# A change to a kernel

A Trainium2 kernel in raw Bass. Each change is traced through the code before it is run; then its result is given, and at the end why.

## The inputs

From the reference program:

~~~python
kernel_name = 'mk_conv_preact_d2_conv_nhwc256_r4_504b0c'
~~~

The reference program's inputs, by name, type and shape:

~~~text
x: float32 [32, 32, 32, 64]
L0_conv_q: float32 [2, 16]
L0_conv_Wk: float32 [64, 32]
L0_conv_Wv: float32 [64, 32]
L0_conv_Wmlp: float32 [32, 4]
L0_conv_alpha: float32 []
L0_conv_We: float32 [4, 3, 3, 64, 64]
L0_conv_be: float32 [4, 64]
L1_conv_Wr: float32 [64, 16]
L1_conv_br: float32 [16]
L1_conv_gamma: float32 [16]
L1_conv_beta: float32 [16]
L1_conv_mean: float32 [16]
L1_conv_var: float32 [16]
L1_conv_Ws: float32 [16, 144]
L1_conv_bs: float32 [144]
L1_conv_Wi: float32 [64, 64]
L1_conv_bi: float32 [64]
~~~

## The kernel

This version passes the check below. Parts that the changes do not touch are left out, as marked.

~~~python
from contextlib import ExitStack
import numpy as np
import concourse.bass as bass
from concourse import mybir
F32 = mybir.dt.float32
F32R = mybir.dt.float32r
BF16 = mybir.dt.bfloat16
ALU = mybir.AluOpType
ACT = mybir.ActivationFunctionType
AX = mybir.AxisListType
B, H, W, C = 32, 32, 32, 64
S = H * W
NP = B // 2
GP = NP // 2
QP = GP // 2
HW = S // 2
PW = W + 2
PS = PW * PW
K = 4
HEADS, DH = 2, 16
D = HEADS * DH
STEPS = 3
PHASES = 2 * STEPS
QUADS = PHASES * QP
LAST = PHASES - 2
TEMP = 1.5
TAPS = 9
# ... lines 28 to 35 left out
T = S // 128
CH = 4
BF16_ONE = 0x3F80
def att_uses():
    uses = [(0, ("gn", 0)), (0, ("scores", 0)), (1, ("values", 0)), (0, ("logits", 0))]
    def attention_map(q):
        return [(0, ("map", q, 0)), (1, ("map", q, 1))]
    uses += attention_map(0)
    uses += [(0, ("permute", 0))] + [(1, ("turn", 13)), (1, ("turn", 14)), (1, ("turn", 15)), (0, ("gn", 2))]
    uses += attention_map(1) + [(1, ("gn", 3))] + attention_map(2) + attention_map(3) + [(0, ("scores", 1)), (1, ("values", 1))]
    uses += [(0, ("logits", 1))] + attention_map(4)
    for p in range(1, PHASES - 1):
        if p == 1:
            uses += [(0, ("permute", 1))]
        uses += [(0, ("scores", p + 1)), (1, ("values", p + 1))] + attention_map(QP * p + 1)
        uses += [(0, ("logits", p + 1))] + attention_map(QP * p + 2) + attention_map(QP * p + 3)
        uses += [(0, ("permute", p + 1))] + attention_map(QP * p + 4)
    for j in range(1, QP):
# ... lines 54 to 60 stand in the diff
ROW = 3 * C
ROW_AT = (1, 0, 2)
class Use:
    def __init__(self, *key):
        at = [k for _, k in ATT_USES].index(key)
        self.unit = ATT_USES[at][0]
        self.before = sum(u == self.unit for u, _ in ATT_USES[:at])
# ... lines 68 to 70 left out
        self.eng, self.sem, self.base, self.n = eng, sem, 0, 0
# ... lines 72 to 81 left out
CUT = H // 2 + 1
SMALL = (4 + K) * D + 29 + K
# ... lines 84 to 89 left out
def chunk(c):
    return slice(c, GP, 2) if c < 2 else slice(CH * c, CH * c + CH)
ORDER = (0, 5, 1, 6, 2, 7, 3, 8, 4)
# ... lines 93 to 95 left out
def build(nc, A, out):
    ctx = ExitStack()
    with ctx:
        def sb(name, shape, dt=F32):
            return ctx.enter_context(nc.sbuf_tensor(name, shape, dt))
        def sem(name):
            return ctx.enter_context(nc.semaphore(name))
        xin = sb("xin", [128, NP, S])
        x = sb("x", [128, NP, S])
        experts = sb("experts", [128, K, 4 * ROW])
        comb = sb("comb", [128, 2, 2, 4 * ROW])
        xpad = sb("xpad", [128, 4, PW, PW])
# ... lines 108 to 110 left out
        sum_sel = cmp[:, :, :, :, :].rearrange("p a i e j -> p (a i e j)")[:, 0:(TAPS + 1) * 32].rearrange("p (t c) -> p t c", c=32)
        wse = sb("wse", [RR, TAPS, 128], F32R)
        row_sums = sb("row_sums", [128, 2, 2, H // 2, PW])
# ... lines 114 to 132 left out
        small = sb("small", [128, SMALL])
        wide = sb("wide", [128, 2 * 128 + 2 * C])
        def packed(tile, first, n):
            return tile[:, first:first + n]
# ... lines 137 to 139 left out
        be_s, earlier, rpar, below, alpha, bi_s = (
            packed(small, (4 + K) * D + first, n) for first, n in ((0, K), (K, K * K), (20, 5), (25, 2), (27, 1), (28, 1)))
        earlier = earlier.rearrange("p (a b) -> p a b", a=K)
# ... lines 143 to 151 left out
        stats = sb("stats", [128, NP, 2, 6])
# ... lines 153 to 168 left out
        stage = x[:, 0:3, :].rearrange("p a b -> p (a b)")
# ... lines 170 to 173 left out
        conv = ctx.enter_context(nc.psum_tensor("conv", [128, 2, S], F32))
        att = ctx.enter_context(nc.psum_tensor("att", [128, 2, S], F32))
# ... lines 176 to 216 left out
        comb_added = [sem("comb_added_a"), sem("comb_added_b")]
        conv_full = sem("conv_full")
        conv_emptied = sem("conv_emptied")
# ... lines 220 to 227 left out
        sums_ready = sem("sums_ready")
        differences_ready = sem("differences_ready")
        middle_full = sem("middle_full")
        middle_copied = sem("middle_copied")
        middle_read = sem("middle_read")
        scale_ready = sem("scale_ready")
        rounded = sem("rounded")
        reduced = sem("reduced")
        short_emptied = sem("short_emptied")
        edge_cleared = sem("edge_cleared")
# ... lines 238 to 243 stand in the diff
        misc_full = sem("misc_full")
        misc_free = sem("misc_free")
        xn_ready = sem("xn_ready")
        xi_ready = sem("xi_ready")
        r_ready = sem("r_ready")
        rhi_ready = sem("rhi_ready")
        rhi_copied = [sem("rhi_copied0"), sem("rhi_copied1")]
# ... lines 251 to 271 left out
        def sum_of(n, h):
            first = 64 * (n ^ h)
            return slice(first, first + 64), slice(n * HW, (n + 1) * HW)
        def img(ap):
            return ap.rearrange("p (a b) -> p a b", a=H)
        def inner(q, n):
            return xpad[:, 2 * (q % 2) + n, 1:H + 1, 1:W + 1]
        own = (slice(0, 64), slice(64, 128))
        def halves():
            return ((h, slice(h * HW, (h + 1) * HW)) for h in range(2))
        def slot(q, n):
            return (q // QP % 2) * GP + q % QP + QP * n
        def sections(q, h):
            return 2 * q + h + 1
        def final_parts(q, h):
            return 2 * (sections(q, h) - 2 * QP * LAST - 2 * sum(s < q for s in SHORT_FINAL))
# ... lines 288 to 299 stand in the diff
            return slice(first, first + C)
# ... lines 301 to 306 stand in the diff
            return sum(hurried(k) for k in range(q + 1))
        def added(q):
            return (K - 1) * (2 + min(q, GATHER_FROM - 1) + 1) + max(0, q - GATHER_FROM + 1)
        def modulated(eng, q):
            for n in range(2):
                use = Use("map", q, n)
                eng.wait_ge(att_free[use.unit], use.freed)
        CONSTS = [
            (experts[:, :, 0:TAPS * C], A["We"].rearrange("p (k t) -> p k t", k=K)),
# ... lines 316 to 326 left out
        def _(eng):
# ... lines 328 to 333 left out
            eng.dma_start(wide[:, :], A["c_wide"]).then_inc(wide_in, 16)
# ... lines 335 to 341 left out
            for n in range(GP):
                eng.wait_ge(turn_full, FIRST.index(n) + 1)
                load_pair(GP + n, n)
            def write_forms():
                eng.wait_ge(forms_ready, 4)
                table = forms[:, :, :].rearrange("k p c -> p k c")
                eng.dma_start(table[:, :, 4 * ROW:7 * ROW], experts[0:C, :, 0:3 * ROW]).then_inc(forms_out, 16)
                eng.dma_start(table[:, :, ROW:4 * ROW], experts[0:C, :, ROW:4 * ROW]).then_inc(forms_out, 16)
                eng.dma_start(table[:, :, 0:ROW], minus_forms[0:C, :, :]).then_inc(forms_out, 16)
            def chosen_of(q):
                p, j = divmod(q, QP)
# ... lines 353 to 356 left out
            def gather(q):
                at = iter(chosen_of(q))
                first, size = (0, 4 * ROW) if q in SHORT else (4 * ROW, TAPS * C)
                for n in range(2):
                    if q == GATHER_FROM:
                        for m in range(2):
                            eng.wait_ge(comb_added[m], added(q - 1))
                    else:
                        eng.wait_ge(comb_added[n], added(q - 1))
                    for m in range(2):
                        for r in range(TOP):
                            eng.dma_start(chosen[own[m], n, r, 0:size],
                                          forms[bass.ds(next(at), 1), :, first:first + size].rearrange("k p c -> (k p) c")).then_inc(gathered[n], 16)
# ... lines 370 to 373 left out
            eng.wait_ge(residual_added, residuals(QP * LAST + 2))
# ... lines 375 to 400 left out
        def _(eng):
# ... lines 402 to 404 left out
            def turn(k):
# ... lines 406 to 418 left out
                for t in range(T):
                    if k < GP:
                        for m in range(2):
                            last = nc.tensor.matmul(unit[own[m], 128 * t:128 * t + 128], ximg[k][:, m, t, :], ident[:, :],
                                                    start=True, stop=True)
                    else:
                        last = nc.tensor.transpose(unit[:, 128 * t:128 * t + 128], xpix[k % GP][:, t, :], ident[:, :])
                last.then_inc(full, 1)
            def group_average(c, pairs, n, averaged, value):
                if c == 1:
                    to, full = conv[:, 1, HW:HW + 2 * n], second_averaged
                    eng.wait_ge(turn_emptied, GP)
                else:
                    use = Use("gn", c)
                    claim(use)
                    to, full = att[:, use.unit, 0:2 * n], att_full[use.unit]
                eng.wait_ge(averaged, value)
                nc.tensor.matmul(to, pair_avg[:, :], mv[:, pairs, :], start=True, stop=True).then_inc(full, 1)
            def attend(p, name, weights):
# ... lines 438 to 445 left out
                for h, cols in halves():
                    for n in range(2):
                        if p > 1 and h == 1 and n == 1:
                            emptied(eng, QP * (p - 1) - 1, 1)
                        for i in range(QP):
                            last = nc.tensor.matmul(att[32 * i:32 * i + 32, use.unit, cols], weights[:, n, :],
                                                    x[:, (p % 2) * GP + 2 * i + n, cols], start=(n == 0), stop=(n == 1))
                last.then_inc(att_full[use.unit], 1)
            def first_attend(n):
# ... lines 455 to 459 left out
                for use, weights in zip(uses, (sw_first, uw_first)):
                    for h, cols in halves():
                        for i in range(QP):
                            last = nc.tensor.matmul(att[32 * i:32 * i + 32, use.unit, cols], weights[:, 2 * i + n, :],
                                                    xin[:, 2 * i + n, cols], start=(n == 0), stop=(n == 1))
                    if n == 1:
                        last.then_inc(att_full[use.unit], 1)
                if n == 1:
                    eng.wait_ge(nmr_ready, 2)
                    eng.wait_ge(turn_emptied, GP)
                    for m in range(2):
                        for i in range(QP):
                            last = nc.tensor.matmul(conv[32 * i:32 * i + 32, 1, 2 * HW - 1:2 * HW], uw[:, m, :],
                                                    nmr[:, 2 * i + m:2 * i + m + 1], start=(m == 0), stop=(m == 1))
                    last.then_inc(shift_full, 1)
            def first_map():
# ... lines 476 to 479 left out
                for h, cols in halves():
                    for m in range(2):
                        for n in range(2):
                            last = nc.tensor.matmul(att[own[m], uses[n].unit, cols], first_sel[own[n], m, :],
                                                    attn[own[n], cols], start=True, stop=True)
                            if h == 1 and m == 1:
                                last.then_inc(att_full[uses[n].unit], 1)
            def logits(p):
                use = Use("logits", p)
                claim(use)
                eng.wait_ge(gated_ready, p + 1)
                nc.tensor.matmul(att[:, use.unit, 0:GP * K], same_image[:, :], zt[:, :],
                                 start=True, stop=True).then_inc(att_full[use.unit], 1)
            def attention_map(q):
                uses = [Use("map", q, n) for n in range(2)]
                for use in uses:
                    claim(use)
                eng.wait_ge(parts_ready, q // QP + 1)
                for h, cols in halves():
                    for m in range(2):
                        for n in range(2):
                            last = nc.tensor.matmul(att[own[m], uses[n].unit, cols], map_sel[own[n], q % QP, m, :],
                                                    parts[own[n], cols], start=True, stop=True)
                            if h == 1 and m == 1:
                                last.then_inc(att_full[uses[n].unit], 1)
            def permute(p):
# ... lines 506 to 508 left out
                for n, rows, to in ((0, 0, 0), (1, 0, 1), (1, 1, 0), (0, 1, 1)):
                    last = nc.tensor.matmul(att[own[to], use.unit, HW * rows:HW * rows + QP * K],
                                            ident[own[rows], own[rows]],
                                            pack[own[rows], p % 2, QP * n:QP * n + QP, :], start=True, stop=True)
                last.then_inc(att_full[use.unit], 1)
            def project(k, s, m):
# ... lines 515 to 517 left out
                for h, cols in halves():
                    last = nc.tensor.matmul(att[own[h], 1, cols], wr[:, :], xn[s][:, cols], start=True, stop=True)
                last.then_inc(misc_full, 1)
            def project_xi(k, s, m):
# ... lines 522 to 524 left out
                for n in range(2):
                    for h, cols in halves():
                        rows, bank = sum_of(n, h)
                        for upper in range(2):
                            last = nc.tensor.matmul(att[rows.start + 32 * upper:rows.start + 32 * upper + 32, 1, bank],
                                                    wi[own[n], 64 * n + 32 * upper:64 * n + 32 * upper + 32],
                                                    xn[s][own[n], cols], start=True, stop=True)
                last.then_inc(misc_full, 1)
            def beside(p, j, h, t):
# ... lines 534 to 557 left out
                elif p < PHASES - 1:
# ... lines 559 to 563 left out
                    elif at == (0, 1, 2):
                        attention_map(q + 1)
                    elif at == (1, 0, 1):
                        logits(p + 1)
                    elif at in ((1, 0, 5), (2, 0, 3), (3, 1, 2)):
                        attention_map(q + 1)
                    elif at == (3, 0, 5):
                        permute(p + 1)
                else:
                    if at == (1, 0, 3):
                        attention_map(q + 1)
                    elif at == (3, 0, 6):
                        eng.wait_ge(att_free[1], sum(u == 1 for u, _ in ATT_USES))
                        project(0, 0, 0)
                    elif at == (3, 1, 2):
                        project_xi(0, 0, 1)
            def beside_short(p, j, at):
                q = QP * p + j
                if j == 0 and at == (0, 0):
                    if p == 1:
                        permute(1)
                    if p < PHASES - 1:
                        attend(p + 1, "scores", sw)
                        attend(p + 1, "values", uw)
                elif at == ((1, 0) if j == 0 else (0, 1)):
                    attention_map(q + 1)
                elif p == PHASES - 1 and j == 2 and at == (3, 0):
                    group_average(4, slice(0, GP), GP, late_mv_ready, GP)
            def convolve_short(p, j):
                q, w = QP * p + j, SHORT.index(QP * p + j)
                odd = [xpad[:, 2 * (q % 2) + n, 1:H + 1:2, :] for n in range(2)]
                even = [xpad[:, 2 * (q % 2) + n, 0:H:2, :] for n in range(2)]
                stages = ((0, 3, [row_sums[:, 0, n, :, :] for n in range(2)]), (1, 0, [row_sums[:, 1, n, :, :] for n in range(2)]),
                          (0, 1, even), (1, 2, odd))
                for n in range(2):
                    eng.wait_ge(comb_added[n], added(q))
                for m, (h, form, rows_in) in enumerate(stages):
                    if m < 2:
                        emptied(eng, q - 1, h)
                        eng.wait_ge(sums_ready, 2 * w + m + 1)
                        if m and q < GATHER_FROM:
                            eng.wait_ge(minus_ready, 2 * (w + 1))
                    else:
                        eng.wait_ge(differences_ready, 2 * w + m - 1)
                        eng.wait_ge(middle_read if h else middle_copied, 2 * (w + 1))
                    for kw in range(3):
                        for n, rows, to in ((0, 0, 0), (1, 0, 1), (1, 1, 0), (0, 1, 1)):
                            last = nc.tensor.matmul(
                                conv[own[to], h, HW * rows:HW * rows + HW],
                                comb[own[rows], q % 2, n, form * ROW + kw * C:form * ROW + kw * C + C],
                                rows_in[n][own[rows], :, kw:kw + W], start=(kw == 0), stop=(kw == 2))
                        if kw == 2:
# ... lines 616 to 621 stand in the diff
                if before > 0:
                    emptied(eng, q - 1, h)
                if q == 0 and h == 1:
                    eng.wait_ge(turn_emptied, EARLY)
                if q - 2 in SHORT and h == 0:
                    eng.wait_ge(edge_cleared, SHORT.index(q - 2) + 1)
                if q == 0 and h == 0:
                    eng.wait_ge(first_rows, 2)
                elif q == 0 or h == 0:
                    modulated(eng, q)
                    for n in range(2):
                        eng.wait_ge(comb_added[n], added(q))
                for t in range(TAPS):
                    kh, kw = divmod(t, 3)
                    if q == 0 and h == 0 and kw == 0:
                        for n in range(2):
                            eng.wait_ge(comb_added[n], (K - 1) * (kh + 1))
                    for n, rows, to in ((0, 0, 0), (1, 0, 1), (1, 1, 0), (0, 1, 1)):
                        last = nc.tensor.matmul(
                            conv[own[to], h, HW * rows:HW * rows + HW], comb[own[rows], q % 2, n, tap(t)],
                            xpad[own[rows], 2 * (q % 2) + n, kh + 16 * h:kh + 16 * h + 16, kw:kw + W],
                            start=(t == 0), stop=(t == TAPS - 1))
                    if t == TAPS - 1:
                        last.then_inc(conv_full, 1)
# ... lines 646 to 656 left out
            turn(8)
            first_attend(1)
            turn(9)
            logits(0)
            first_map()
            for k in range(GP + 2, EARLY):
                turn(k)
# ... lines 664 to 669 stand in the diff
                    for h in range(2):
                        convolve(p, j, h)
            eng.wait_ge(final_emptied, FINAL_PARTS - 2)
            for n in range(2):
                eng.wait_ge(att_free[n], sum(u == n for u, _ in ATT_USES))
            def turn_back(k, m):
                eng.wait_ge(misc_free, m)
                eng.wait_ge(fin_ready, k + 1)
                cols = fin.rearrange("c (p t) -> c t p", t=T)
                for t in range(T):
                    last = nc.tensor.transpose(att[:, 1, 128 * t:128 * t + 128], cols[:, t, :], ident[:, :])
                last.then_inc(misc_full, 1)
            def expand(k, s, i):
                e = k * TAPS + i
                unit = (s * TAPS + i) % 2
# ... lines 685 to 687 left out
                for h, cols in halves():
                    if not (isinstance(k, int) and k == 0 and i < 2):
                        eng.wait_ge(prod_ready, 2 * (e - 2) + h + 1)
                    nc.tensor.matmul(conv[:, unit, cols], wse[:, ORDER[i], :], rstk[s][0:RR, cols],
                                     start=True, stop=True).then_inc(exp_full, 1)
            def add_up(k, r):
                if r == 0 and k > 0:
                    eng.wait_ge(sum_emptied, PARTS_OF_SUM * k)
                eng.wait_ge(prod_ready, 2 * (k * TAPS + ROUNDS[r][-1] + 1))
                for i in ROUNDS[r]:
                    t = ORDER[i]
                    for n in range(2):
                        for h, cols in halves():
                            rows, bank = sum_of(n, h)
                            own_rows = slice(64 * n, 64 * n + 64)
                            for upper in (range(2) if t == TAPS // 2 else [int(t > TAPS // 2)]):
                                q = slice(rows.start + 32 * upper, rows.start + 32 * upper + 32)
                                last = nc.tensor.matmul(att[q, 0, bank], sum_sel[own_rows, t + upper, :],
                                                        prod[i][own_rows, cols], start=(r == 0), stop=(r == len(ROUNDS) - 1))
                last.then_inc(sum_done, 1)
            def involve(k, s, first=False, last=False):
# ... lines 709 to 718 left out
                if not last:
# ... lines 720 to 752 left out
        def _(eng):
            eng.dma_start(ident[:, :], A["c_ident"]).then_inc(turn_consts_in, 16)
            eng.dma_start(small[:, :], A["c_small"]).then_inc(soon_consts_in, 16)
# ... lines 756 to 787 left out
            def begin_combine(q):
                p, j = divmod(q, QP)
                if q >= 2:
                    eng.wait_ge(conv_full, sections(q - 2, 1))
                if j == 0 and p < 2:
                    eng.wait_ge(route_step, ROUTE_STEPS * p + WSEL_STEP)
                elif j == 0:
# ... lines 795 to 797 left out
                if q in SHORT:
                    if q < GATHER_FROM:
                        eng.wait_ge(forms_ready, 3)
                    taps = [slice(0, 4 * ROW)]
                elif q == 0:
                    taps = [slice(ROW_AT[kh] * ROW, (ROW_AT[kh] + 1) * ROW) for kh in range(3)]
                else:
                    taps = [slice(0, TAPS * C)]
                for cols in taps:
                    for n in range(int(hurried(q)), 2):
                        if q >= GATHER_FROM:
                            eng.wait_ge(gathered[n], 64 * (q - GATHER_FROM + 1))
                            first, weight = chosen[:, n, 0, cols], top_weight[:, p % 2, j + QP * n, 0:1]
                        else:
                            first, weight = experts[:, 0, cols], wsel[:, p % 2, j + QP * n, 0:1]
                        nc.scalar.activation(comb[:, q % 2, n, cols], first, ACT.Identity, scale=weight).then_inc(comb_begun[n], 1)
            def empty_conv(q, h):
                p, j = divmod(q, QP)
                eng.wait_ge(conv_full, sections(q, h))
                if j == 0 and h == 0:
                    eng.wait_ge(bias_ready, p + 1)
                for n in range(2):
                    nc.scalar.activation(x[:, slot(q, n), h * HW:(h + 1) * HW], conv[:, h, n * HW:(n + 1) * HW],
                                         ACT.Identity, bias=bias[:, p % 2, n, j:j + 1]).then_inc(conv_emptied, 1)
            def copy_middle(q):
                p, j = divmod(q, QP)
                if j == 0:
# ... lines 825 to 834 stand in the diff
                    eng.wait_ge(scale_ready, p)
                    nc.scalar.activation(attn[:, :], attn[:, :], ACT.Copy, scale=soft[:, 6:7]).then_inc(attn_ready, 1)
                    eng.wait_ge(attn_ready, p + 1)
                    for m in range(2):
                        use = Use("map", QP * p - 1, m)
                        eng.wait_ge(att_full[use.unit], use.full)
                else:
                    eng.wait_ge(reduced, 2 * (p - 1) + n)
                nc.scalar.activation(parts[:, :], attn[:, :], ACT.Copy).then_inc(parts_ready if n == 2 else rounded, 1)
            def late_stats(q, n):
                k, before = slot(q, n), 2 * (q - QP * LAST) + n
                if q in SHORT:
# ... lines 847 to 849 left out
                part = stats[:, k, 0, 0:1]
# ... lines 851 to 856 left out
            def expanded_weights():
                late = Steps(eng, late_setup)
                eng.wait_ge(late_consts_in, 16 * len(LATE_CONSTS))
                late.then(nc.scalar.activation(
                    st_exp.rearrange("p (g j t) -> p g j t", g=G16, j=C // G16),
                    st_ws.rearrange("p (g t) -> p g t", g=G16).unsqueeze(2).to_broadcast([RR, G16, C // G16, TAPS]), ACT.Copy))
                for n in range(2):
                    late.then(nc.scalar.activation(st_bd[:, :, 64 * n:64 * n + 64], st_exp.rearrange("p (t c) -> p t c", t=TAPS),
# ... lines 865 to 902 left out
            for p in range(1, PHASES):
                for j in range(QP):
# ... lines 905 to 907 left out
                    if p < PHASES - 1 and j == 0:
                        exponentials(p + 1)
                    if q in SHORT:
                        copy_middle(q)
                    if p < PHASES - 1 and j == 1:
                        route_exp(p + 1)
                    if p < PHASES - 1 and j == 2:
                        round_attention(p + 1, 0)
# ... lines 916 to 923 stand in the diff
                            late_stats(q - 2, n)
                    if q == QP * (PHASES - 1) + 1:
                        expanded_weights()
            eng.wait_ge(nmr_ready, 5)
            eng.wait_ge(pads_zeroed, 4)
            def normalise2(k, s):
                nc.scalar.activation(xn[s], xin[:, k, :], ACT.Identity, bias=nmr[:, bass.ds(k, 1)],
                                     scale=rstd[:, bass.ds(k, 1)]).then_inc(xn_ready, 1)
            def empty_xi(s, m):
                eng.wait_ge(misc_full, m + 1)
                for n in range(2):
                    for h in range(2):
                        rows, bank = sum_of(n, h)
                        done = nc.scalar.activation(
                            xip[s][own[n], 1 + 16 * h:17 + 16 * h, 1:W + 1],
                            att[rows, 1, bank].rearrange("p (a b) -> p a b", b=W), ACT.Identity, bias=bi_s[rows, 0:1])
                done.then_inc(misc_free, 1)
            def empty_r(k, s, m):
# ... lines 942 to 944 left out
                for h, cols in halves():
                    done = nc.scalar.activation(r64[:, cols], att[own[h], 1, cols], ACT.Relu, bias=rsc[own[h], 3:4],
                                                scale=rsc[own[h], 1:2])
# ... lines 948 to 950 left out
            def empty_sum(k):
                eng.wait_ge(sum_done, len(ROUNDS) * (k + 1))
                for n in range(2):
                    for h, cols in halves():
                        rows, bank = sum_of(n, h)
                        nc.scalar.activation(fin[64 * n:64 * n + 64, cols], att[rows, 0, bank], ACT.Copy)\
# ... lines 957 to 963 left out
            def involve(k, s, first=False, last=False):
                m = 2 if first else 3 * k + 2
                if not last:
# ... lines 967 to 969 left out
                if not last:
                    empty_r(k + 1, 1 - s, m)
                    empty_xi(1 - s, m + 1)
                if not first:
                    empty_pix(k - 1, 1 - s, m if last else m + 2)
# ... lines 975 to 987 left out
            for n in range(2):
                rows, bank = sum_of(n, 1)
                nc.scalar.activation(fin[own[n], HW:S], att[rows, 0, bank], ACT.Copy).then_inc(last_copied, 1)
# ... lines 991 to 995 left out
        def _(eng):
# ... lines 997 to 1002 left out
            def group_norm(src, pairs, n, full, freed):
                avg = src.rearrange("p (k s) -> p k s", s=2)
                rows = mv[:, pairs, :]
# ... lines 1006 to 1117 left out
            def modulate(q, images=(0, 1)):
                if q >= 2:
                    eng.wait_ge(conv_full, sections(q - 2, 1))
                if q - 2 in SHORT:
                    v.memset(xpad[:, 2 * (q % 2):2 * (q % 2) + 2, 0, :], 0.0).then_inc(edge_cleared, 1)
                for n in images:
                    use = Use("map", q, n)
                    eng.wait_ge(att_full[use.unit], use.full)
                    v.scalar_tensor_tensor(inner(q, n), img(att[:, use.unit, :]), 1.0, img(x[:, slot(q, n), :]),
                                           ALU.add, ALU.mult).then_inc(att_free[use.unit], 1)
            def modulate_rows(q, lo, hi):
                for n in range(2):
# ... lines 1130 to 1133 left out
                    if hi == H:
# ... lines 1135 to 1137 left out
            def first_combine(kh):
                cols = slice(ROW_AT[kh] * ROW, (ROW_AT[kh] + 1) * ROW)
                for e in range(1, K):
                    for n in range(2):
                        if e == 1:
                            eng.wait_ge(comb_begun[n], kh + 1)
                        else:
                            eng.wait_ge(comb_added[n], (K - 1) * kh + e - 1)
                        v.scalar_tensor_tensor(comb[:, 0, n, cols], experts[:, e, cols], wsel[:, 0, QP * n, e:e + 1],
                                               comb[:, 0, n, cols], ALU.mult, ALU.add).then_inc(comb_added[n], 1)
            def sum_rows(q):
                w = SHORT.index(q)
                pads = xpad[:, 2 * (q % 2):2 * (q % 2) + 2, :, :]
                modulated(eng, q)
                if w:
# ... lines 1153 to 1162 stand in the diff
                    for n in range(2):
                        eng.wait_ge(comb_added[n], added(q))
# ... lines 1165 to 1185 stand in the diff
            def combine(q):
                p, j = divmod(q, QP)
                cols = slice(0, 4 * ROW if q in SHORT else TAPS * C)
                for e in range(1, K):
                    for n in range(2):
                        if e > 1:
                            eng.wait_ge(comb_added[n], (K - 1) * (2 + q) + e - 1)
                        else:
                            eng.wait_ge(comb_begun[n], 2 + q + 1)
                        v.scalar_tensor_tensor(comb[:, q % 2, n, cols], experts[:, e, cols], wsel[:, p % 2, j + QP * n, e:e + 1],
                                               comb[:, q % 2, n, cols], ALU.mult, ALU.add).then_inc(comb_added[n], 1)
            def combine_two(q):
                p, j = divmod(q, QP)
                cols = slice(0, 4 * ROW if q in SHORT else TAPS * C)
                def weight(n, r):
                    return top_weight[:, p % 2, j + QP * n, r:r + 1]
                if hurried(q):
                    eng.wait_ge(conv_full, sections(q - 2, 1))
                    eng.wait_ge(gathered[0], 64 * (q - GATHER_FROM + 1))
                    v.tensor_scalar(comb[:, q % 2, 0, cols], chosen[:, 0, 0, cols], weight(0, 0), None, ALU.mult)\
                        .then_inc(own_begun, 1)
                for n in range(2):
# ... lines 1208 to 1211 left out
                    v.scalar_tensor_tensor(comb[:, q % 2, n, cols], chosen[:, n, 1, cols], weight(n, 1),
                                           comb[:, q % 2, n, cols], ALU.mult, ALU.add).then_inc(comb_added[n], 1)
            def final(q, h):
                p, j = divmod(q, QP)
                eng.wait_ge(conv_full, sections(q, h))
                for n in range(2):
                    to = xin[:, slot(q, n), h * HW:(h + 1) * HW]
                    v.scalar_tensor_tensor(to, conv[:, h, n * HW:(n + 1) * HW], bias[:, p % 2, n, j:j + 1], to,
                                           ALU.add, ALU.add).then_inc(final_emptied, 1)
            def channel_stats(k):
                for n in range(2):
                    gn.then(v.bn_stats(stats[:, k, n, :], xin[:, k, n * HW:(n + 1) * HW]))
                v.bn_aggr(mv[:, k, :], stats[:, k, :, :]).then_inc(mv_ready, 1)
            def turned_stats(k):
                if k < GP:
                    eng.wait_ge(turn_emptied, FIRST.index(k) + 1)
                elif k < EARLY:
# ... lines 1229 to 1233 left out
            def add_residual(q):
                eng.wait_ge(short_emptied, 2 * SHORT.index(q) + 2)
                first = slot(q, 0)
                both = xin[:, first:first + QP + 1:QP, :]
                first = first if q < QP * (PHASES - 1) else SPARE
                v.tensor_tensor(both, both, x[:, first:first + QP + 1:QP, :], ALU.add).then_inc(residual_added, 1)
# ... lines 1240 to 1315 left out
            modulate_rows(0, CUT, H)
# ... lines 1317 to 1328 left out
            modulate(1)
# ... lines 1330 to 1335 left out
            modulate(2)
            modulate(3)
# ... lines 1338 to 1348 left out
            modulate(4)
# ... lines 1350 to 1353 left out
            for p in range(1, PHASES):
                for j in range(QP):
                    q = QP * p + j
                    attended = p < PHASES - 1
                    if q == QUADS - 1:
                        use = Use("gn", 4)
                        group_norm(att[:, use.unit, 0:2 * GP], slice(0, GP), GP, (att_full[use.unit], use.full), (att_free[use.unit], use.freed))
                        eng.wait_ge(late_lo, 2)
                        hi_of = wse[:, :, :].rearrange("p a b -> p (a b)")
# ... lines 1363 to 1369 stand in the diff
                        reduce_attention(p + 1, 0)
                    if q - 1 in SHORT_FINAL:
                        add_residual(q - 1)
                    if q + 1 < QUADS:
                        if j == 1 and attended:
                            read_logits(p + 1)
                            shift_logits(p + 1)
                        if q == QP:
                            row_max(p + 1)
                        (combine_two if q + 1 >= GATHER_FROM else combine)(q + 1)
                        if j == 0 and attended:
                            if q > QP:
                                row_max(p + 1)
# ... lines 1383 to 1393 stand in the diff
                        if q >= QP * LAST and q not in SHORT and j == 3:
                            final(q, 0)
                        if q not in SHORT:
                            modulate(q + 1)
                        if q >= QP * LAST and q not in SHORT and j < 3:
                            final(q, 0)
                        if q + 1 in SHORT:
# ... lines 1401 to 1406 stand in the diff
                        final_stats(q - 1)
            final(QUADS - 1, 1)
            eng.wait_ge(final_emptied, FINAL_PARTS)
            def product(k, s, i, first):
                e = k * TAPS + i
                unit = (s * TAPS + i) % 2
                kh, kw = divmod(ORDER[i], 3)
# ... lines 1414 to 1417 left out
                for h in range(2):
                    rows = slice(16 * h, 16 * h + 16)
                    eng.wait_ge(exp_full, 2 * e + h + 1)
                    v.tensor_tensor(img(prod[i])[:, rows, :], img(conv[:, unit, :])[:, rows, :],
                                    xip[s][:, kh + 16 * h:kh + 16 * h + 16, kw:kw + W], ALU.mult).then_inc(prod_ready, 1)
            def involve(k, s, first=False):
                for i in range(TAPS):
# ... lines 1425 to 1428 left out
            group_norm(att[:, 1, 0:2 * GP], slice(GP, NP), GP, (misc_full, 5), (misc_free, 5))
# ... lines 1430 to 1436 left out
            for n in range(2):
                rows, bank = sum_of(n, 0)
                v.tensor_tensor(fin[own[n], 0:HW], att[rows, 0, bank], xin[own[n], NP - 1, 0:HW], ALU.add).then_inc(last_added, 1)
            for n in range(2):
                eng.wait_ge(last_copied, n + 1)
                v.tensor_tensor(fin[own[n], HW:S], fin[own[n], HW:S], xin[own[n], NP - 1, HW:S], ALU.add).then_inc(last_added, 1)
            eng.wait_ge(last_turned, 2)
            eng.wait_ge(stored[1], (NP - 2) * 16)
            v.tensor_copy(pix[1][:, T // 2:T, :], att[:, 1, HW:S].rearrange("p (t c) -> p t c", t=T // 2)).then_inc(last_emptied[1], 1)
        @block.gpsimd
        def _(eng):
# ... lines 1448 to 1450 left out
            v.memset(xpad[:, :, :, :], 0.0).then_inc(pads_in, 1)
# ... lines 1452 to 1469 left out
            def row_forms():
                middle, upper, lower, plus = (experts[:, :, n * ROW:(n + 1) * ROW] for n in range(4))
                eng.wait_ge(consts_in, CONSTS_IN)
                v.tensor_tensor(plus, upper, lower, ALU.add).then_inc(forms_ready, 1)
# ... lines 1474 to 1479 left out
                v.tensor_tensor(minus_forms[:, :, :], plus, middle, ALU.subtract).then_inc(forms_ready, 1)
# ... lines 1481 to 1534 left out
            v.tensor_tensor(bd, bd, wse[:, :, :].rearrange("p a b -> p (a b)").bitcast(F32), ALU.subtract).then_inc(late_lo, 1)
# ... lines 1536 to 1568 left out
def constants():
# ... lines 1570 to 1576 left out
    for t in range(TAPS):
        for c in range(C):
            upper, o = divmod((t * C + c) // TAPS, 32)
# ... lines 1580 to 1592 left out
def small_constants(a):
# ... lines 1594 to 1597 left out
    def both(v):
# ... lines 1599 to 1626 left out
~~~

## The check

Each version is built for the chip and then run in the instruction-level simulator with its race detector on. The run must end, and the outputs must be finite and agree with the reference within bounds. A version can fail by a data race, a semaphore race, a deadlock, NaN or inf, wrong values, a read of memory that it has not written, or a refusal by the build. The simulator fills memory that was never written with NaN and refuses most reads of bytes that still belong to an earlier tile.

## Change 1, to the kernel above

~~~diff
--- before.py
+++ after.py
@@ -54,7 +54,8 @@
         uses += attention_map(QP * (PHASES - 1) + j)
     return uses + [(0, ("gn", 4))]
 ATT_USES = att_uses()
-SHORT = tuple(QP * p + j for p in range(1, PHASES) for j in (0, 2))
+HALF = tuple(QP * p + 1 for p in (2, 3))
+SHORT = tuple(sorted(HALF + tuple(QP * p + j for p in range(1, PHASES) for j in (0, 2))))
 SHORT_FINAL = tuple(q for q in SHORT if q >= QP * LAST)
 FINAL_PARTS = 2 * 2 * (2 * QP - len(SHORT_FINAL))
 SPARE = 3
@@ -238,6 +239,7 @@
         residual_added = sem("residual_added")
         final_emptied = sem("final_emptied")
         mv_ready = sem("mv_ready")
+        half_ready = sem("half_ready")
         late_mean = sem("late_mean")
         late_mv_ready = sem("late_mv_ready")
         pads_zeroed = sem("pads_zeroed")
@@ -288,12 +290,15 @@
         def residuals(q):
             return sum(s <= q for s in SHORT_FINAL)
         def emptied(eng, q, h):
-            if q in SHORT:
+            if q in HALF and h == 0:
+                eng.wait_ge(short_emptied, 2 * SHORT.index(q) + 2)
+            elif q in SHORT and q not in HALF:
                 eng.wait_ge(short_emptied, 2 * SHORT.index(q) + h + 1)
             elif q >= QP * LAST:
                 eng.wait_ge(final_emptied, final_parts(q, h))
             else:
-                eng.wait_ge(conv_emptied, 2 * (sections(q, h) - 2 * sum(s < q for s in SHORT)))
+                by_pairs = 2 * sum(s < q for s in SHORT) - sum(s < q for s in HALF) + int(q in HALF)
+                eng.wait_ge(conv_emptied, 2 * (sections(q, h) - by_pairs))
         def tap(t):
             kh, kw = divmod(t, 3)
             first = ROW_AT[kh] * ROW + kw * C
@@ -301,6 +306,15 @@
         def rows_of(q, h):
             first = slot(q, 0) if q < QP * (PHASES - 1) else SPARE
             return x[:, first:first + QP + 1:QP, :].rearrange("p n (r e c) -> p n r e c", e=2, c=W)[:, :, :, h, :]
+        def pairs_of(q):
+            return H // 4 if q in HALF else H // 2
+        def quarter(unit):
+            return unit.rearrange("p (n m r c) -> p n m r c", n=2, m=2, c=W)
+        half_pieces = ((0, 0, 3, stats[:, :, :, :].rearrange("p k n s -> p (k n s)")), (1, 0, 2, packed(wide, 2 * 128, 2 * C)),
+                       (1, 2, 3, packed(small, 2 * D, C)))
+        def half_weights(n, kw):
+            piece, first = next((piece, first) for image, first, end, piece in half_pieces if image == n and first <= kw < end)
+            return piece[:, (kw - first) * C:(kw - first + 1) * C]
         def hurried(q):
             return q - 1 in SHORT and q % QP == QP - 1 and q < QP * LAST
         def hurried_upto(q):
@@ -616,6 +630,49 @@
                             last.then_inc(middle_full if m < 2 else conv_full, 1)
                         else:
                             beside_short(p, j, (m, kw))
+            def convolve_half(p, j):
+                q, w = QP * p + j, SHORT.index(QP * p + j)
+                even, odd = ([xpad[:, 2 * (q % 2) + n, first:first + H // 2:2, :] for n in range(2)] for first in range(2))
+                images = ((0, 0, 0), (1, 0, 1), (1, 1, 0), (0, 1, 1))
+                def stage(m, form, rows_in):
+                    for kw in range(3):
+                        for n, rows, to in images:
+                            first = HW * rows + HW // 2 * m
+                            last = nc.tensor.matmul(
+                                conv[own[to], 0, first:first + HW // 2],
+                                comb[own[rows], q % 2, n, form * ROW + kw * C:form * ROW + kw * C + C],
+                                rows_in[n][own[rows], :, kw:kw + W], start=(kw == 0), stop=(kw == 2))
+                    return last
+                def taps_of(first, end):
+                    for t in range(first, end):
+                        kh, kw = divmod(t, 3)
+                        for n, rows, to in images:
+                            weights = half_weights(n, kw)[own[rows], :] if kh == 1 else comb[own[rows], q % 2, n, tap(t)]
+                            last = nc.tensor.matmul(
+                                conv[own[to], 1, HW * rows:HW * rows + HW], weights,
+                                xpad[own[rows], 2 * (q % 2) + n, kh + 16:kh + 32, kw:kw + W],
+                                start=(t == 0), stop=(t == TAPS - 1))
+                    return last
+                for n in range(2):
+                    eng.wait_ge(comb_added[n], added(q))
+                emptied(eng, q - 1, 0)
+                for m, form in ((0, 3), (1, 0)):
+                    eng.wait_ge(sums_ready, 2 * w + m + 1)
+                    stage(m, form, [row_sums[:, m, n, 0:H // 4, :] for n in range(2)]).then_inc(middle_full, 1)
+                    if m == 0:
+                        logits(p + 1)
+                emptied(eng, q - 1, 1)
+                modulated(eng, q)
+                taps_of(0, 3)
+                attention_map(q + 1)
+                eng.wait_ge(half_ready, len(half_pieces) * (HALF.index(q) + 1))
+                taps_of(3, 5)
+                for m, form, rows_in in ((0, 1, even), (1, 2, odd)):
+                    eng.wait_ge(differences_ready, 2 * w + m + 1)
+                    eng.wait_ge(middle_read, 2 * (w + 1))
+                    last = stage(m, form, rows_in)
+                last.then_inc(conv_full, 1)
+                taps_of(5, TAPS).then_inc(conv_full, 1)
             def convolve(p, j, h):
                 q = QP * p + j
                 before = sections(q, h) - 2
@@ -664,6 +721,9 @@
             eng.wait_ge(turn_emptied, GP + 2)
             for p in range(PHASES):
                 for j in range(QP):
+                    if QP * p + j in HALF:
+                        convolve_half(p, j)
+                        continue
                     if QP * p + j in SHORT:
                         convolve_short(p, j)
                         continue
@@ -825,10 +885,11 @@
                     eng.wait_ge(bias_ready, p + 1)
                 if q >= QP * (PHASES - 1):
                     eng.wait_ge(residual_added, residuals(q - 1))
-                eng.wait_ge(middle_full, 2 * SHORT.index(q) + 1)
+                eng.wait_ge(middle_full, 2 * SHORT.index(q) + 1 + int(q in HALF))
                 for n in range(2):
-                    nc.scalar.activation(rows_of(q, 1)[:, n, :, :],
-                                         conv[:, 0, n * HW:(n + 1) * HW].rearrange("p (r c) -> p r c", c=W),
+                    size = W * pairs_of(q)
+                    nc.scalar.activation(rows_of(q, 1)[:, n, 0:pairs_of(q), :],
+                                         conv[:, 0, n * HW:n * HW + size].rearrange("p (r c) -> p r c", c=W),
                                          ACT.Identity, bias=bias[:, p % 2, n, j:j + 1]).then_inc(middle_copied, 1)
             def round_attention(p, n):
                 if n == 0:
@@ -916,8 +977,8 @@
                     if p < PHASES - 1 and j == 3:
                         round_attention(p + 1, 1)
                         round_attention(p + 1, 2)
-                    if p < LAST and q not in SHORT:
-                        for h in range(2):
+                    if p < LAST and (q not in SHORT or q in HALF):
+                        for h in range(int(q in HALF), 2):
                             empty_conv(q, h)
                     if q - 2 >= QP * LAST:
                         for n in range(2):
@@ -1153,10 +1214,10 @@
                     eng.wait_ge(middle_full, 2 * w)
                 else:
                     eng.wait_ge(forms_out, 16 * FORMS_WRITTEN)
-                v.tensor_tensor(row_sums[:, 0, :, :, :], pads[:, :, 1:H + 1:2, :], pads[:, :, 2:H + 2:2, :], ALU.add)\
-                    .then_inc(sums_ready, 1)
-                v.tensor_tensor(row_sums[:, 1, :, :, :], pads[:, :, 2:H + 2:2, :], pads[:, :, 1:H + 1:2, :], ALU.subtract)\
-                    .then_inc(sums_ready, 1)
+                count = pairs_of(q)
+                upper, lower = pads[:, :, 1:2 * count + 1:2, :], pads[:, :, 2:2 * count + 2:2, :]
+                v.tensor_tensor(row_sums[:, 0, :, 0:count, :], upper, lower, ALU.add).then_inc(sums_ready, 1)
+                v.tensor_tensor(row_sums[:, 1, :, 0:count, :], lower, upper, ALU.subtract).then_inc(sums_ready, 1)
             def subtract_rows(q):
                 pads = xpad[:, 2 * (q % 2):2 * (q % 2) + 2, :, :]
                 if q < GATHER_FROM:
@@ -1165,21 +1226,37 @@
                         v.tensor_tensor(comb[:, q % 2, n, 0:ROW], comb[:, q % 2, n, 3 * ROW:4 * ROW], comb[:, q % 2, n, 0:ROW],
                                         ALU.subtract).then_inc(minus_ready, 1)
                 eng.wait_ge(sums_ready, 2 * SHORT.index(q) + 2)
+                count = 2 * pairs_of(q)
                 for first in range(2):
-                    rows = pads[:, :, first:H + first:2, :]
-                    v.tensor_tensor(rows, rows, pads[:, :, first + 2:H + first + 1:2, :], ALU.subtract)\
+                    rows = pads[:, :, first:count + first:2, :]
+                    v.tensor_tensor(rows, rows, pads[:, :, first + 2:count + first + 1:2, :], ALU.subtract)\
                         .then_inc(differences_ready, 1)
             def middle_rows(q):
                 eng.wait_ge(middle_full, 2 * SHORT.index(q) + 2)
                 eng.wait_ge(middle_copied, 2 * SHORT.index(q) + 2)
                 both = conv[:, 1, :].rearrange("p (n r c) -> p n r c", n=2, c=W)
-                v.tensor_tensor(rows_of(q, 0), rows_of(q, 1), both, ALU.add).then_inc(middle_read, 1)
-                v.tensor_tensor(rows_of(q, 1), rows_of(q, 1), both, ALU.subtract).then_inc(middle_read, 1)
+                if q in HALF:
+                    both = quarter(conv[:, 0, :])[:, :, 1, :, :]
+                upper, lower = (rows_of(q, h)[:, :, 0:pairs_of(q), :] for h in range(2))
+                v.tensor_tensor(upper, lower, both, ALU.add).then_inc(middle_read, 1)
+                v.tensor_tensor(lower, lower, both, ALU.subtract).then_inc(middle_read, 1)
                 eng.wait_ge(middle_read, 2 * SHORT.index(q) + 2)
             def finish_rows(q, h):
-                eng.wait_ge(conv_full, sections(q, h))
+                eng.wait_ge(conv_full, sections(q, 0 if q in HALF else h))
                 both = conv[:, h, :].rearrange("p (n r c) -> p n r c", n=2, c=W)
-                v.tensor_tensor(rows_of(q, h), rows_of(q, h), both, ALU.subtract if h else ALU.add).then_inc(short_emptied, 1)
+                if q in HALF:
+                    both = quarter(conv[:, 0, :])[:, :, h, :, :]
+                rows = rows_of(q, h)[:, :, 0:pairs_of(q), :]
+                v.tensor_tensor(rows, rows, both, ALU.subtract if h else ALU.add).then_inc(short_emptied, 1)
+            def middle_weights(q):
+                if HALF.index(q):
+                    eng.wait_ge(conv_full, sections(HALF[HALF.index(q) - 1], 1))
+                for n in range(2):
+                    eng.wait_ge(comb_added[n], added(q))
+                for n, first, end, piece in half_pieces:
+                    cols = slice(first * C, end * C)
+                    v.tensor_tensor(piece, comb[:, q % 2, n, 3 * ROW:4 * ROW][:, cols], comb[:, q % 2, n, 0:ROW][:, cols],
+                                    ALU.subtract).then_inc(half_ready, 1)
             def reduce_attention(p, n):
                 eng.wait_ge(rounded, 2 * (p - 1) + n + 1)
                 v.scalar_tensor_tensor(attn[:, :], parts[:, :], below[:, n:n + 1], attn[:, :], ALU.mult, ALU.add).then_inc(reduced, 1)
@@ -1363,7 +1440,8 @@
                         v.scalar_tensor_tensor(hi_of, hi_of.bitcast(F32), masks[:, 3:4], st_bd.rearrange("p t c -> p (t c)"),
                                                ALU.mult, ALU.add).then_inc(wse_ready, 1)
                     if q - 1 in SHORT:
-                        finish_rows(q - 1, 1)
+                        if q not in HALF and q - 1 not in HALF:
+                            finish_rows(q - 1, 1)
                     elif q - 1 >= QP * LAST and q != QP * (PHASES - 1):
                         final(q - 1, 1)
                     if j == 3 and attended:
@@ -1383,11 +1461,18 @@
                             weigh(p + 1)
                         if q in SHORT:
                             ahead = (0,) if j == 0 or q == QUADS - 2 else (0, 1)
-                            modulate(q + 1, ahead)
-                            middle_rows(q)
+                            if q in HALF:
+                                middle_rows(q)
+                                modulate(q + 1)
+                                for h in range(2):
+                                    finish_rows(q, h)
+                            else:
+                                modulate(q + 1, ahead)
+                                middle_rows(q)
                             if ahead == (0,):
                                 modulate(q + 1, (1,))
-                            finish_rows(q, 0)
+                            if q not in HALF:
+                                finish_rows(q, 0)
                         if j == 3 and attended:
                             reduce_attention(p + 1, 1)
                             permuted(p + 1)
@@ -1401,6 +1486,9 @@
                             sum_rows(q + 1)
                             if q == QP * (PHASES - 1) - 1:
                                 final(q, 1)
+                            if q + 1 in HALF:
+                                finish_rows(q, 1)
+                                middle_weights(q + 1)
                             subtract_rows(q + 1)
                     if q == QUADS - 1:
                         final(q, 0)
~~~

### Trace

1. Hunks in order.
- `HALF` = (9, 13). `SHORT` = 4, 6, 8, 9, 10, 12, 13, 14, 16, 18, 20, 22, so w(8)=2, w(9)=3, w(10)=4, w(13)=6.
- New semaphore `half_ready`.
- `emptied`: new targets on `short_emptied` and `conv_emptied`.
- `pairs_of`, `quarter`, `half_pieces` (views of `stats`, `wide[:,256:384]`, `small[:,64:128]`), `half_weights`.
- `convolve_half` on TensorE: row pairs into `conv[:,0]`, nine taps into `conv[:,1]`; called for q=9, 13.
- `copy_middle`: later `middle_full` target, 8 pairs.
- ScalarE loop: `empty_conv(q,1)` for HALF.
- `sum_rows`, `subtract_rows`, `middle_rows`, `finish_rows` cut to 8 pairs; new `middle_weights`.
- VectorE loop: `finish_rows` calls moved.

2. Does `conv_emptied` match its increments? Non-short quads 0, 1, 2, 3, 5, 7 give 4 each, 24 in all. `empty_conv(9,1)` adds 2, giving 26.
- emptied(9,1): 2·(20 − (6−0+1)) = 26.
- emptied(11,0): 2·(23 − (10−1)) = 28; emptied(11,1) = 30.
- emptied(13,1): 2·(28 − (12−1+1)) = 32.
- emptied(15,1): 2·(32 − (16−2)) = 36 = 32 + 4.
All agree. `convolve_half` increments `conv_full` twice, so `sections` holds.

3. Does each short quad still give two `short_emptied` increments in order? Trip q=8: `finish_rows(8,0)` gives 5, the moved `finish_rows(8,1)` gives 6. Trip q=9 skips the top call and runs both halves: 7, 8. Trip q=10 skips the top call (9 in HALF), and its `elif` is not reached; `finish_rows(10,0)` gives 9. Trip q=11 gives 10. TensorE asks for 5 and 6 at q=9, and `2*3+2` = 8 at q=10. `middle_full`, `middle_copied`, `middle_read`, `sums_ready` and `differences_ready` each rise by 2 for q=9, reaching 8.

4. Do the two quarters in one bank spoil each other's sums? `first = HW*rows + 256*m` puts m=0 and m=1 in the same bank. The Trainium skill, "PSUM — Partial Sum Buffer", states that a starting matmul clears the written-bits, not the data, of the whole bank on its quadrants, and that matmuls complete in program order. `stage` runs kw=0..2 of m=0 to the end before m=1 starts, so the clear meets a finished sum. The four images use distinct (bank `rows`, partitions `to`) pairs, and each row tile keeps its own bank. The tap group stays open in `conv[:,1]` while the stages write `conv[:,0]` and `attention_map` writes `att`; those are other banks.

5. Do two engines meet in one bank at q=9?
- `copy_middle` waits `middle_full` 2·3+1+1 = 8, after both stages.
- `middle_rows` waits `middle_copied` 8 before reading quarter 1.
- The second stages wait `middle_read` 8.
- `finish_rows(9,h)` waits `conv_full` 19 and reads `conv[:,0]` while TensorE writes `conv[:,1]`.
- `taps_of(0,3)` follows `emptied(eng, q - 1, 1)` = 6, VectorE's last read of `conv[:,1]`.
- `empty_conv(9,1)` waits `conv_full` 20, and q=10 waits 26 before reusing those banks.
Every pair has its wait.

6. Are the middle weights right? `piece = comb[3*ROW:] − comb[0:ROW]`. For gathered quads `table[:, :, 0:ROW]` holds `minus_forms` = plus − middle, so the difference is middle. For q < `GATHER_FROM`, column block 0 would still hold middle before `subtract_rows`, and the result would be wrong. `GATHER_FROM` is left out. But `hurried(7)` is true, `begin_combine` then skips n=0, and only `combine_two` fills it, which needs 7 ≥ `GATHER_FROM`. So 9 and 13 are gathered. `tap(t)` for kh=0 and 2 reads blocks 1 and 2, upper and lower, as in the 4·ROW layout. Piece widths: `stats` 16·2·6 = 192 = 3C, `wide` 128 = 2C, `small` 64 = C. `half_weights(1,2)` takes `small` at offset 0. All are fp32 SBUF from partition 0.

7. Are the pieces ordered? TensorE waits `half_ready` 3, then 6, before tap 3. The rewrite at q=13 waits `conv_full` 20. `comb[:,1]` is overwritten for q=11 only after `conv_full` `sections(9,1)`, which follows `half_ready` 3. `late_stats` first runs at q=18, after ScalarE waited `conv_full` 28 in `empty_conv(13,1)`. The lines naming `wide[:,256:384]` and `small[:,64:128]` (137 to 151) are left out; no printed line shows a reader of those columns after q=8.

8. Does the in-place subtraction touch the rows the taps read? With count=16, first=0 writes rows 0, 2..14 and reads 2..16; first=1 writes 1..15 and reads 3..17. The taps read rows 16 to 33, which are only read. `even` and `odd` are 8 rows × 32 = 256 columns, matching the output. Row 0 is spoiled, and `modulate(11)` clears it since 9 is in `SHORT`. Up to q=15 the memsets come at q = 6, 8, 10, 11, 12, 14, 15, once each; the doubled `modulate(9)` has 7, not short. `convolve` waits `edge_cleared` 4 at q=11 and 7 at q=15, the matching counts.

9. Writes to `x`: pairs 0..7 cover columns 0:512, and `empty_conv(9,1)` covers 512:1024. Bias enters once in each. `copy_middle` overwrites the slot that `modulate(9)` read; `middle_full` follows `sums_ready`, which follows `modulated(eng, q)`. `finish_rows` follows the `middle_read` 8 wait at the end of `middle_rows`. `sum_rows(10)` waits `middle_full` 8 before rewriting `row_sums`. `attend(4)` reads columns 0:512 of these slots after TensorE passed `short_emptied` 8, and columns 512:1024 after `emptied(11,1)` too.

10. Is there a cycle? TensorE at q=9 needs sums 7 and 8, `short_emptied` 6, `half_ready` 3 and differences 8. All come from VectorE's trip q=8, which needs `conv_full` 18 and map 9. `logits(3)` then `attention_map(10)` follows the `ATT_USES` order. The claim for map 10 needs `read_logits(3)`, first in VectorE's trip q=9. `middle_read` 8 needs `combine_two(10)`, whose `begin_combine(10)` waits `conv_full` 18, and `middle_copied` 8, which needs only `middle_full` 8. `modulate(10)` needs map 10, issued before TensorE waits on `middle_read`. The bypassed `beside` calls printed for j=1 are (1,0,1) and (1,0,5), both reissued. The call sites of `gather` and `begin_combine` and the increment of `gated_ready` are left out. The printed waits form no loop; q=13 repeats this with w=6.

11. Forecast. Counts, banks, weights and row ranges all close on printed lines, and no SBUF or PSUM space is added. The riskiest new access is TensorE's read of the borrowed pieces, closed by `eng.wait_ge(half_ready, len(half_pieces) * (HALF.index(q) + 1))` and by the `conv_full` wait in `middle_weights`. The remaining exposure is an unseen later use of the overwritten `wide` or `small` columns, which would give wrong values, and below that an unseen count built on `SHORT`. The version is expected to pass.

Verdict before the run: it passes the check (chance of passing: 77 in 100).

### Result

The version passed the check.

## Why change 1 passed

A near version failed with a data race:

~~~text
PsumBankConflict: PSUM bank conflict (core 0): Activation READ(conv) and the earlier PE WRITE(conv) both use PSUM bank 0, partitions 0-31, and nothing orders them: the earlier instruction is PE instruction #1025 and engine Activation is only synchronized with PE instructions through #1015.
Prior Instruction I-3569 :  PE Matmult out=[dt.float32@conv_set+256:[[2048, 64], [1, 256]]] in=[dt.float32@row_sums_set+1090:[[2176, 64], [34, 8], [1, 32]], dt.float32@comb_set+1664:[[3072, 64], [1, 64]]] start_tensor_calc=False stop_tensor_calc=True tile_size=(64, 64) tile_position=(0, 0) 
[cut]
~~~

From that version to this one:

~~~diff
--- before.py
+++ after.py
@@ -670,5 +670,5 @@
                 for m, form, rows_in in ((0, 1, even), (1, 2, odd)):
                     eng.wait_ge(differences_ready, 2 * w + m + 1)
-                    eng.wait_ge(middle_read if m else middle_copied, 2 * (w + 1))
+                    eng.wait_ge(middle_read, 2 * (w + 1))
                     last = stage(m, form, rows_in)
                 last.then_inc(conv_full, 1)
@@ -886,5 +886,5 @@
                 if q >= QP * (PHASES - 1):
                     eng.wait_ge(residual_added, residuals(q - 1))
-                eng.wait_ge(middle_full, 2 * SHORT.index(q) + 1)
+                eng.wait_ge(middle_full, 2 * SHORT.index(q) + 1 + int(q in HALF))
                 for n in range(2):
                     size = W * pairs_of(q)
~~~

The weakest place is `conv[:, 0, :]` in a `HALF` quad. `first = HW * rows + HW // 2 * m` puts both first stages into the same banks, m=0 at columns 0:256 and m=1 at 256:512. The Trainium skill, "PSUM — Partial Sum Buffer", states that two engines on one bank × quadrant collide even at different addresses, so guards go by bank. `copy_middle` waits `middle_full` for `2 * SHORT.index(q) + 1 + int(q in HALF)`, which is 8 at q=9 and comes after both stages.

The near version waited for 7. ScalarE then read quarter 0 while stage m=1 could still be writing. The message names that writer: output `conv_set+256`, 256 columns, input `row_sums_set+1090` (1088 for m=1, plus kw=2), stop flag set, and weights at 1664 = 1536 + 128 (odd q, form 0). The Activation reader is likely `copy_middle`. Message and skill agree.

`convolve_short` keeps the plain target safely, since its m=1 stage writes `conv[:, 1]`.

The other differing line makes the second stage m=0 wait `middle_read`, because `middle_rows` reads quarter 1 of those banks. Its failure alone is not run. The simulator pass settles nothing about the chip.

The trace in hindsight. Step 5 decided it: "`copy_middle` waits `middle_full` 2·3+1+1 = 8, after both stages", together with the `middle_read` 8 wait on the second stages. Step 6 inferred `GATHER_FROM` ≤ 7 from `hurried(7)` without seeing the constant. Step 7 rested on left-out lines naming the `wide` and `small` columns. Step 10 rested on left-out call sites of `gather`, `begin_combine` and `beside`. The pass settles these for the simulator and the test's inputs: the middle weights agree within bounds, no later reader of the borrowed columns spoils the output, and no unseen count on `SHORT` deadlocks.

To carry over. When a change packs two matmul stages that had separate PSUM banks into column ranges of one bank, recheck every wait by bank: a reader of either range must be ordered with the writes to both on its quadrants, and a later writer there with the reads of both.
